# A change to a kernel

A Trainium2 kernel in raw Bass. Each change is traced through the code before it is run; then its result is given, and at the end why.

## The inputs

The reference program's inputs, by name, type and shape:

~~~text
x: float32 [32, 256, 128]
adj: float32 [32, 256, 256]
L0_gnn_w_se: float32 [3, 128]
L0_gnn_b_se: float32 [3]
L0_gnn_conv1_w: float32 [128, 128, 1]
L0_gnn_bn1_g: float32 [128]
L0_gnn_bn1_b: float32 [128]
L0_gnn_bn1_m: float32 [128]
L0_gnn_bn1_v: float32 [128]
L0_gnn_conv2_w: float32 [128, 128, 17]
L0_gnn_bn2_g: float32 [128]
L0_gnn_bn2_b: float32 [128]
L0_gnn_bn2_m: float32 [128]
L0_gnn_bn2_v: float32 [128]
L0_gnn_w_msg: float32 [128, 128]
L0_gnn_b_msg: float32 [128]
L0_gnn_w_ih: float32 [384, 256]
L0_gnn_b_ih: float32 [384]
L0_gnn_w_hh: float32 [384, 128]
L0_gnn_b_hh: float32 [384]
L1_gnn_eps: float32 [1]
L1_gnn_W1: float32 [128, 256]
L1_gnn_b1: float32 [256]
L1_gnn_W2: float32 [256, 128]
L1_gnn_b2: float32 [128]
~~~

## The kernel

This version passes the check below. Parts that the changes do not touch are left out, as marked.

~~~python
import concourse.bass as bass
from concourse import mybir
from contextlib import ExitStack
F32 = mybir.dt.float32
F32R = mybir.dt.float32r
ALU = mybir.AluOpType
ACT = mybir.ActivationFunctionType
BN_EPS = 1e-5
LN_EPS = 1e-5
def build_program(nc, x, adj, w_se, b_se, conv1_w, bn1_g, bn1_b, bn1_m, bn1_v, conv2_w, bn2_g, bn2_b, bn2_m,
                  bn2_v, w_msg, b_msg, w_ih, b_ih, w_hh, b_hh, eps, W1, b1, W2, b2, out):
    B, N, D = x.shape
    HID = W1.shape[1]
    TAPS = conv2_w.shape[2]
    P = 128
    BP = 2
    PAIRS = B // BP
    M = N // 2
    T = BP * N
    TILES = T // P
    PAD = TAPS // 4
    MP = M + 2 * PAD
    EVEN, ODD = (TAPS + 1) // 2, TAPS // 2
    assert D == P and M == P and HID == 2 * P and TAPS == 17 and PAIRS % 2 == 0 and PAIRS >= 4
    SUM = 0
    EVEN_TAP = SUM + ODD
    ODD_TAP = EVEN_TAP + EVEN
    GATE = ODD_TAP + ODD
    BLOCKS = GATE + 9
    FROM_CONV, FROM_NMP, FROM_X = range(3)
    GATE_R, GATE_Z, GATE_N = range(3)
    S_ROWS = 24
    S_PAD = 32
    SW = P + 4
# ... lines 35 to 37 left out
    with ExitStack() as ctx:
        def sb(name, shape, dt=F32):
            return ctx.enter_context(nc.sbuf_tensor(name, shape, dt))
        def sem(name):
            return ctx.enter_context(nc.semaphore(name))
        ps = ctx.enter_context(nc.psum_tensor("ps", [P, 8, 512], F32))
        CA, CB, DA, DB, GR, GNH, GNI, GZ = range(8)
        ident = sb("ident", [P, P])
# ... lines 46 to 58 left out
        gin1_hi = sb("gin1_hi", [P, HID], F32R)
        gin1_lo = sb("gin1_lo", [P, HID], F32R)
        gin2 = sb("gin2", [P, 2, D])
# ... lines 62 to 71 left out
        b1_col = sb("b1_col", [P, 2])
# ... lines 73 to 76 left out
        b2_row = sb("b2_row", [P, D])
        diag = sb("diag", [P, BP, 2, 2, P])
        minus_half = sb("minus_half", [P, TILES])
# ... lines 80 to 82 left out
        xT = [sb(f"xT{k}", [P, T]) for k in range(2)]
# ... lines 84 to 97 left out
        adjT = [sb(f"adjT{k}", [P, BP, 512]) for k in range(2)]
# ... lines 99 to 109 left out
        n_t = sb("n_t", [P, T])
        d = sb("d", [P, T])
        e = sb("e", [P, T])
        yT = sb("yT", [P, T])
        st1 = sb("st1", [P, TILES, 6])
        mean1 = sb("mean1", [P, TILES])
        half1 = sb("half1", [P, TILES])
        sq1 = sb("sq1", [P, TILES])
        var1 = sb("var1", [P, TILES])
        rstd1 = sb("rstd1", [P, TILES])
        shift1 = sb("shift1", [P, TILES])
        neg_mean1 = sb("neg_mean1", [P, TILES])
        x1 = sb("x1", [P, TILES, D])
        x1b = sb("x1b", [P, TILES, D])
        h_hi = sb("h_hi", [P, T], F32R)
        h_lo = sb("h_lo", [P, T], F32R)
        hidden = sb("hidden", [P, 2, T])
        y2 = sb("y2", [P, TILES, D])
        st2 = sb("st2", [P, TILES, 6])
        mean2 = sb("mean2", [P, TILES])
        half2 = sb("half2", [P, TILES])
        sq2 = sb("sq2", [P, TILES])
        var2 = sb("var2", [P, TILES])
        rstd2 = sb("rstd2", [P, TILES])
        shift2 = sb("shift2", [P, TILES])
        neg_mean2 = sb("neg_mean2", [P, TILES])
        out_nat = sb("out_nat", [P, TILES, D])
# ... lines 137 to 165 left out
        gin_split = sem("gin_split")
# ... lines 167 to 170 left out
        out_free = sem("out_free")
# ... lines 172 to 178 left out
        y_turned = sem("y_turned")
        conv2_done = sem("conv2_done")
        xn_done = sem("xn_done")
        agg_done = sem("agg_done")
# ... lines 183 to 185 left out
        hidden0_done = sem("hidden0_done")
        hidden1_done = sem("hidden1_done")
        gin_done = sem("gin_done")
# ... lines 189 to 191 left out
        n_ready = sem("n_ready")
        rows_ready = sem("rows_ready")
        exp_ready = sem("exp_ready")
        x1_ready = sem("x1_ready")
        xc_hi_ready = sem("xc_hi_ready")
        xn_hi_ready = sem("xn_hi_ready")
        h_hi_ready = sem("h_hi_ready")
        hidden_ready = sem("hidden_ready")
        xT_ready = sem("xT_ready")
        h1_ready = sem("h1_ready")
        out_ready = sem("out_ready")
        s_ready = sem("s_ready")
        msg_added = sem("msg_added")
        u_ready = sem("u_ready")
        w_ready = sem("w_ready")
        base_ready = sem("base_ready")
        e_ready = sem("e_ready")
        y_ready = sem("y_ready")
        ln1_stats = sem("ln1_stats")
        ln1_sums = sem("ln1_sums")
        ln1_terms = sem("ln1_terms")
        ln1_var = sem("ln1_var")
# ... lines 214 to 218 left out
        h_ready = sem("h_ready")
# ... lines 220 to 226 left out
        y2_ready = sem("y2_ready")
        ln2_stats = sem("ln2_stats")
        ln2_sums = sem("ln2_sums")
        ln2_terms = sem("ln2_terms")
        ln2_var = sem("ln2_var")
# ... lines 232 to 235 left out
        d_ready = sem("d_ready")
        ln1_rstd = sem("ln1_rstd")
        ln1_shift = sem("ln1_shift")
        x1b_ready = sem("x1b_ready")
        ln2_rstd = sem("ln2_rstd")
        ln2_shift = sem("ln2_shift")
        N_ROWS, N_COLUMNS = 4, 3 + 3 + 2
        block = ctx.enter_context(nc.Block())
        @block.sync
        def _(sp):
            sp.dma_start(x_nat[:], x_pairs[0]).then_inc(x_loaded, 16)
            sp.dma_start(conv1_nat[:], conv1_w.rearrange("o i k -> o (i k)")).then_inc(conv1_loaded, 16)
            for k, vector in enumerate((bn1_v, bn1_g, bn1_b, bn1_m)):
                sp.dma_start(bn[:, 0, k:k + 1], vector.unsqueeze(1)).then_inc(bn_loaded, 16)
            sp.dma_start(msg_nat[:], w_msg).then_inc(msg_loaded, 16)
            sp.dma_start(se_nat[:], w_se).then_inc(msg_loaded, 16)
            sp.dma_start(adj_nat[:], adj_pairs[0]).then_inc(adj_loaded, 16)
            sp.dma_start(gin1[:], W1).then_inc(gin_loaded, 16)
            sp.dma_start(gin2[:], W2.rearrange("(h p) d -> p h d", h=2)).then_inc(gin_loaded, 16)
            def iteration(i, previous, current, following):
                if current and following:
                    sp.wait_ge(x_turned, i + 1)
                    sp.dma_start(x_nat[:], x_pairs[i + 1]).then_inc(x_loaded, 16)
                    sp.wait_ge(adj_turned, i + 1)
                    sp.dma_start(adj_nat[:], adj_pairs[i + 1]).then_inc(adj_loaded, 16)
                if previous:
                    sp.wait_ge(out_ready, i)
                    sp.dma_start(out_pairs[i - 1], out_nat[:].rearrange("p (b q) d -> p b q d", b=BP))\
                        .then_inc(out_free, 16)
            iteration(0, False, True, True)
            with sp.Fori(1, PAIRS - 2, 2) as t:
                iteration(t, True, True, True)
                iteration(t + 1, True, True, True)
            iteration(PAIRS - 1, True, True, False)
            iteration(PAIRS, True, False, False)
            sp.wait_ge(out_free, 16 * (PAIRS + 1))
        @block.gpsimd
        def _(pool):
# ... lines 274 to 288 left out
            pool.wait_ge(bn_var, 1)
            pool.tensor_tensor(bn_r[:], bn_t[:], minus_half[:, 0:2], ALU.pow).then_inc(bn_rsqrt, 1)
            for dst, vector in ((bih, b_ih), (bhh, b_hh), (b1_col, b1)):
                for k in range(vector.shape[0] // P):
# ... lines 293 to 299 left out
            pool.memset(diag[:], 0.0).then_inc(pads_ready, 1)
            def build_lr(n):
                hi, lo = lr[:, :, 0:3], lr[:, :, 6:9]
                pool.wait_ge(s_ready, n)
                pool.tensor_tensor(s_sq[:], s_nat[:], s_nat[:], ALU.mult)
                pool.tensor_tensor(lr[:, :, 12:15], s_nat[:], s_nat[:], ALU.mult)
                pool.tensor_copy(hi, s_nat[:]).then_inc(s_hi_ready, 1)
                pool.wait_ge(s_hi_ready, n)
                pool.tensor_tensor(lo, s_nat[:], hi.bitcast(F32), ALU.subtract)
                pool.tensor_tensor(lr[:, :, 15:18], s_sq[:], lr[:, :, 12:15].bitcast(F32),
                                   ALU.subtract).then_inc(s_lo_ready, 1)
                pool.tensor_copy(lr[:, :, 3:6], hi.bitcast(F32))
                for at in (0, 6):
                    pool.tensor_scalar(lr[:, :, S_PAD + at:S_PAD + at + 3], hi.bitcast(F32), -2.0, 0.0,
                                       ALU.mult, ALU.add)
                pool.wait_ge(s_lo_ready, n)
                pool.tensor_tensor(lr[:, :, S_PAD + 18:S_PAD + 24], lr[:, :, 12:18].bitcast(F32),
                                   zeros[:], ALU.add)
                pool.tensor_copy(lr[:, :, 9:12], lo.bitcast(F32))
                for at in (3, 9):
                    ins = pool.tensor_scalar(lr[:, :, S_PAD + at:S_PAD + at + 3], lo.bitcast(F32), -2.0, 0.0,
                                             ALU.mult, ALU.add)
                ins.then_inc(lr_built, 1)
            def iteration(i, b, previous, current, following):
                if previous:
                    pool.wait_ge(ln1_var, i)
                    pool.tensor_tensor(neg_mean1[:], mean1[:], minus_half[:], ALU.mult)
                    pool.tensor_tensor(rstd1[:], var1[:], minus_half[:], ALU.pow).then_inc(ln1_rstd, 1)
                    pool.wait_ge(ln1_rstd, i)
                    pool.tensor_tensor(shift1[:], neg_mean1[:], rstd1[:], ALU.mult).then_inc(ln1_shift, 1)
                    pool.wait_ge(x1_ready, i)
                    pool.tensor_tensor(x1b[:], x1[:], b2_row[:].unsqueeze(1).to_broadcast([P, TILES, D]),
                                       ALU.add).then_inc(x1b_ready, 1)
                if current:
                    pool.wait_ge(n_ready, i + 1)
                    pool.tensor_tensor(d[:], xT[b][:], n_t[:], ALU.subtract).then_inc(d_ready, 1)
                if following:
                    build_lr(i + 2)
                if previous:
                    pool.wait_ge(ln2_var, i)
                    pool.tensor_tensor(neg_mean2[:], mean2[:], minus_half[:], ALU.mult)
                    pool.tensor_tensor(rstd2[:], var2[:], minus_half[:], ALU.pow).then_inc(ln2_rstd, 1)
                    pool.wait_ge(ln2_rstd, i)
                    pool.tensor_tensor(shift2[:], neg_mean2[:], rstd2[:], ALU.mult).then_inc(ln2_shift, 1)
            iteration(-1, 1, False, False, True)
            pool.wait_ge(gin_loaded, 16 * 2)
            pool.tensor_copy(gin1_hi[:], gin1[:]).then_inc(gin_hi_ready, 1)
            pool.wait_ge(gin_hi_ready, 1)
            pool.tensor_tensor(gin1_lo[:], gin1[:], gin1_hi[:].bitcast(F32), ALU.subtract).then_inc(gin_split, 1)
            pool.wait_ge(rows_loaded, 16 * N_ROWS)
            iteration(0, 0, False, True, True)
            with pool.Fori(1, PAIRS - 2, 2) as t:
                iteration(t, 1, True, True, True)
                iteration(t + 1, 0, True, True, True)
            iteration(PAIRS - 1, 1, True, True, False)
            iteration(PAIRS, 0, True, False, False)
        WAVES = [(2, 0, 4), (3, 4, 4), (4, 8, 4), (5, 12, 4), (6, 16, 4), (7, 20, 4), (2, 24, 4), (4, 28, 4), (5, 32, 2)]
        assert sum(n for _, _, n in WAVES) == BLOCKS
        def waves_to(block_):
            return 1 + max(n for n, (_, first, _) in enumerate(WAVES) if first <= block_)
        @block.scalar
        def _(act):
            act.dma_start(conv2_nat[:], conv2_w).then_inc(conv2_loaded, 16)
            for k, vector in enumerate((bn2_v, bn2_g, bn2_b, bn2_m)):
                act.dma_start(bn[:, 1, k:k + 1], vector.unsqueeze(1)).then_inc(bn_loaded, 16)
            act.dma_start(ih_nat[:], w_ih.rearrange("(g o) i -> o g i", g=3)).then_inc(gates_loaded, 16)
            act.dma_start(hh_nat[:], w_hh.rearrange("(g o) i -> o g i", g=3)).then_inc(gates_loaded, 16)
            def iteration(i, b, previous, current, following):
                if previous:
                    act.wait_ge(ln1_shift, i)
                    for t in range(TILES):
                        ins = act.activation(x1[:, t, :], ps[:, GR, t * P:(t + 1) * P], ACT.Identity,
                                             bias=shift1[:, t:t + 1], scale=rstd1[:, t:t + 1])
                    ins.then_inc(x1_ready, 1)
                if current:
                    act.wait_ge(conv_added, i + 1)
                    act.activation(xc_hi[:], conv_x[:], ACT.Relu).then_inc(xc_hi_ready, 1)
                if previous:
                    act.wait_ge(agg_done, i)
                    act.activation(h_hi[:], ps[:, CA, :], ACT.Copy).then_inc(h_hi_ready, 1)
                if current:
                    act.wait_ge(xn_done, i + 1)
                    act.activation(xn_hi[:], ps[:, GNI, :], ACT.Copy).then_inc(xn_hi_ready, 1)
                if previous:
                    act.wait_ge(hidden0_done, i)
                    act.activation(hidden[:, 0, :], ps[:, DA, :], ACT.Relu, bias=b1_col[:, 0:1])
                    act.wait_ge(hidden1_done, i)
                    act.activation(hidden[:, 1, :], ps[:, DB, :], ACT.Relu, bias=b1_col[:, 1:2])\
                        .then_inc(hidden_ready, 1)
                if following:
                    act.wait_ge(x_turned, i + 2)
                    act.activation(xT[1 - b][:], ps[:, CA, :], ACT.Copy).then_inc(xT_ready, 1)
                if current:
                    if not previous:
                        act.wait_ge(setup_done, 1)
                    act.wait_ge(r_done, i + 1)
                    act.activation(r_t[:], ps[:, GR, :], ACT.Tanh, bias=b_rs[:], scale=0.5).then_inc(r_tanh, 1)
                    act.wait_ge(z_done, i + 1)
                    act.activation(z_t[:], ps[:, GZ, :], ACT.Tanh, bias=b_zs[:], scale=-0.5)\
# ... lines 399 to 409 left out
                if current:
                    act.wait_ge(w_ready, i + 1)
                    act.activation(n_t[:], w[:], ACT.Tanh, bias=bih[:, GATE_N:GATE_N + 1]).then_inc(n_ready, 1)
                if following and not current:
                    act.wait_ge(msgse_turned, 1)
                    act.activation(msgse[:, 0:P + 3], ps[:, CB, 0:P + 3], ACT.Copy).then_inc(msgse_ready, 1)
                    for n in range(6):
                        copy_wave(n)
                if following:
                    act.wait_ge(msg_added, i + 2)
                    act.activation(msg[:], msg_pre[:], ACT.Relu).then_inc(msg_ready, 1)
                    if not current:
                        for n in range(6, len(WAVES)):
                            copy_wave(n)
                    act.wait_ge(lr_turned, i + 2)
                    act.activation(left[:], ps[0:S_ROWS, DB, :], ACT.Copy)
                    act.activation(right[:], ps[S_PAD:S_PAD + S_ROWS, DB, :], ACT.Copy).then_inc(rows_ready, 1)
                    act.wait_ge(dist_done, i + 2)
                    act.activation(expd[:], ps[:, DA:DB + 1, :], ACT.Exp, scale=-1.0).then_inc(exp_ready, 1)
                if previous:
                    act.wait_ge(ln2_shift, i)
                    act.wait_ge(out_free, 16 * i)
                    for t in range(TILES):
                        ins = act.activation(out_nat[:, t, :], y2[:, t, :], ACT.Identity,
                                             bias=shift2[:, t:t + 1], scale=rstd2[:, t:t + 1])
                    ins.then_inc(out_ready, 1)
            def copy_wave(n):
                bank, first, blocks = WAVES[n]
                act.wait_ge(w_turned, n + 1)
                act.activation(w_hi[:, first:first + blocks, :], ps[:, bank, 0:blocks * P], ACT.Copy)\
                    .then_inc(w_hi_ready, 1)
            act.wait_ge(conv1_turned, 1)
            act.activation(conv1_hi[:], ps[:, CB, 0:P], ACT.Copy).then_inc(conv1_hi_ready, 1)
            iteration(-1, 1, False, False, True)
            iteration(0, 0, False, True, True)
            with act.Fori(1, PAIRS - 2, 2) as t:
                iteration(t, 1, True, True, True)
                iteration(t + 1, 0, True, True, True)
            iteration(PAIRS - 1, 1, True, True, False)
            iteration(PAIRS, 0, True, False, False)
        @block.vector
        def _(dve):
            dve.wait_ge(conv1_hi_ready, 1)
            dve.tensor_tensor(conv1_lo[:], ps[:, CB, 0:P], conv1_hi[:].bitcast(F32), ALU.subtract)\
                .then_inc(conv1_split, 1)
            dve.wait_ge(bn_loaded, 16 * 8)
            dve.tensor_scalar(bn_t[:], bn[:, :, 0], BN_EPS, None, ALU.add).then_inc(bn_var, 1)
            def join_halves(i, st, mean, half, sq, var, eps_, sums, terms, done):
                dve.tensor_tensor(mean[:], st[:, :, 1], st[:, :, 4], ALU.add)
                dve.tensor_tensor(half[:], st[:, :, 1], st[:, :, 4], ALU.subtract)
                dve.tensor_tensor(var[:], st[:, :, 2], st[:, :, 5], ALU.add).then_inc(sums, 1)
                dve.wait_ge(sums, i)
                dve.tensor_tensor(sq[:], half[:], half[:], ALU.mult)
                dve.tensor_scalar(var[:], var[:], 1.0 / D, eps_, ALU.mult, ALU.add).then_inc(terms, 1)
                dve.wait_ge(terms, i)
                dve.scalar_tensor_tensor(var[:], sq[:], 0.25, var[:], ALU.mult, ALU.add).then_inc(done, 1)
            def iteration(i, b, previous, current, following):
                if previous:
                    dve.wait_ge(y_turned, i)
                    for t in range(TILES):
                        ins = dve.bn_stats(st1[:, t, :], ps[:, GR, t * P:(t + 1) * P])
                    ins.then_inc(ln1_stats, 1)
                    dve.wait_ge(ln1_stats, i)
                    join_halves(i, st1, mean1, half1, sq1, var1, 4 * LN_EPS, ln1_sums, ln1_terms, ln1_var)
                if current:
                    dve.wait_ge(adj_turned, i + 1)
                    dve.tensor_tensor(amask[:], ps[:, DA:DB + 1, :], expd[:], ALU.mult).then_inc(amask_ready, 1)
                    dve.tensor_tensor(adjT[b][:], ps[:, DA:DB + 1, :],
                                      diag[:].rearrange("c b q p m -> c b (q p m)"), ALU.add)\
                        .then_inc(adjT_ready, 1)
                    dve.wait_ge(conv2_done, i + 1)
                    dve.tensor_tensor(conv_x[:], ps[:, CB, :], base[:].rearrange("c b p m -> c (b p m)"),
                                      ALU.add).then_inc(conv_added, 1)
                    dve.wait_ge(xc_hi_ready, i + 1)
                    dve.scalar_tensor_tensor(xc_lo[:], conv_x[:], 0.0, xc_hi[:].bitcast(F32), ALU.max,
                                             ALU.subtract).then_inc(xc_ready, 1)
                if previous:
                    dve.wait_ge(h_hi_ready, i)
                    dve.tensor_tensor(h_lo[:], ps[:, CA, :], h_hi[:].bitcast(F32), ALU.subtract)\
                        .then_inc(h_ready, 1)
                if current:
                    dve.wait_ge(xn_hi_ready, i + 1)
                    dve.tensor_tensor(xn_lo[:], ps[:, GNI, :], xn_hi[:].bitcast(F32), ALU.subtract)\
                        .then_inc(xn_ready, 1)
                if following:
                    dve.wait_ge(xT_ready, i + 2)
                    dve.tensor_copy(x_hi[:], xT[1 - b][:]).then_inc(x_hi_ready, 1)
                    dve.wait_ge(x_hi_ready, i + 2)
                    dve.tensor_tensor(x_lo[:], xT[1 - b][:], x_hi[:].bitcast(F32), ALU.subtract)\
                        .then_inc(x_ready, 1)
                    if not current:
                        dve.wait_ge(bn_rsqrt, 1)
                        dve.tensor_tensor(bn_scale[:], bn[:, :, 1], bn_r[:], ALU.mult).then_inc(bn_scaled, 1)
                        dve.wait_ge(bn_scaled, 1)
                        dve.tensor_tensor(bn_t[:], bn[:, :, 3], bn_scale[:], ALU.mult).then_inc(bn_mean, 1)
                        dve.wait_ge(bn_mean, 1)
                        dve.tensor_tensor(bn_shift[:], bn[:, :, 2], bn_t[:], ALU.subtract).then_inc(bn_ready, 1)
                        dve.wait_ge(taps_summed, 1)
                        dve.tensor_scalar(sums_nat[:], sums_nat[:], bn_scale[:, 1:2], None, ALU.mult).then_inc(conv2_scaled, 1)
                        dve.tensor_scalar(conv2_nat[:], conv2_nat[:], bn_scale[:, 1:2], None, ALU.mult)\
                            .then_inc(conv2_scaled, 1)
                if current:
                    dve.wait_ge(r_tanh, i + 1)
                    dve.tensor_scalar(r[:], r_t[:], 0.5, 0.5, ALU.mult, ALU.add).then_inc(r_ready, 1)
                    dve.wait_ge(r_ready, i + 1)
                    dve.scalar_tensor_tensor(u[:], ps[:, GNH, :], bhh[:, GATE_N:GATE_N + 1], r[:], ALU.add,
                                             ALU.mult).then_inc(u_ready, 1)
                    dve.wait_ge(n_done, i + 1)
                    dve.wait_ge(u_ready, i + 1)
                    dve.tensor_tensor(w[:], ps[:, GNI, :], u[:], ALU.add).then_inc(w_ready, 1)
                if following:
                    dve.wait_ge(h1_ready, i + 2)
# ... lines 522 to 530 left out
                    dve.tensor_tensor(hs[:, 3, :, 0:MP - 1], hs[:, 0, :, 1:MP], hs[:, 1, :, 0:MP - 1],
                                      ALU.subtract).then_inc(diffs_ready, 1)
                    tiles = ps[:, CB:DB + 1:2, 0:2 * SW].rearrange("c k (t f) -> c k t f", t=2)
                    dve.wait_ge(msg_done, i + 2)
# ... lines 535 to 544 left out
                        .then_inc(msg_added, 1)
                if current:
                    dve.wait_ge(z_tanh, i + 1)
                    dve.wait_ge(d_ready, i + 1)
                    dve.scalar_tensor_tensor(e[:], z_t[:], 1.0, d[:], ALU.add, ALU.mult).then_inc(e_ready, 1)
                    dve.wait_ge(e_ready, i + 1)
                    dve.scalar_tensor_tensor(yT[:], xT[b][:], 4.0, e[:], ALU.mult, ALU.subtract)\
                        .then_inc(y_ready, 1)
                if previous:
                    dve.wait_ge(gin_done, i)
                    dve.wait_ge(x1b_ready, i)
                    dve.tensor_tensor(y2[:], ps[:, DA, :].rearrange("c (t f) -> c t f", t=TILES), x1b[:], ALU.add)\
                        .then_inc(y2_ready, 1)
                    dve.wait_ge(y2_ready, i)
                    for t in range(TILES):
                        ins = dve.bn_stats(st2[:, t, :], y2[:, t, :])
                    ins.then_inc(ln2_stats, 1)
                    dve.wait_ge(ln2_stats, i)
                    join_halves(i, st2, mean2, half2, sq2, var2, LN_EPS, ln2_sums, ln2_terms, ln2_var)
                if following and not current:
                    for n in range(3, 6):
                        split_wave(n)
# ... lines 567 to 574 left out
                if following and not current:
# ... lines 576 to 578 left out
                    dve.tensor_tensor(b_rz[:], bih[:, 0:2], bhh[:, 0:2], ALU.add)
                    dve.tensor_scalar(eps1[:], eps_col[:], 1.0, None, ALU.add).then_inc(bias_summed, 1)
                    dve.wait_ge(bias_summed, 1)
                    dve.tensor_scalar(b_rs[:], b_rz[:, 0:1], 0.5, None, ALU.mult)
                    dve.tensor_scalar(b_zs[:], b_rz[:, 1:2], -0.5, None, ALU.mult).then_inc(setup_done, 1)
                    dve.wait_ge(ident_ready, 1)
                    dve.wait_ge(pads_ready, 2)
# ... lines 586 to 589 left out
                    dve.wait_ge(eps_ready, 1)
            def split_wave(n):
                bank, first, blocks = WAVES[n]
                dve.wait_ge(w_hi_ready, n + 1)
                dve.tensor_tensor(w_lo[:, first:first + blocks, :], ps[:, bank, 0:blocks * P],
                                  w_hi[:, first:first + blocks, :].bitcast(F32), ALU.subtract).then_inc(w_split, 1)
            iteration(-1, 1, False, False, True)
            iteration(0, 0, False, True, True)
            with dve.Fori(1, PAIRS - 2, 2) as t:
                iteration(t, 1, True, True, True)
                iteration(t + 1, 0, True, True, True)
            iteration(PAIRS - 1, 1, True, True, False)
            iteration(PAIRS, 0, True, False, False)
        @block.tensor
        def _(pe):
            def split_product(dst, block_, moving_hi, moving_lo, start, stop):
                pe.matmul(dst, w_hi[:, block_, :], moving_hi, start=start, stop=False)
                pe.matmul(dst, w_hi[:, block_, :], moving_lo, start=False, stop=False)
                return pe.matmul(dst, w_lo[:, block_, :], moving_hi, start=False, stop=stop)
            def parity_conv(dst, blocks, part, first, end):
                for a in range(first, end):
                    ins = split_product(dst, blocks[a], hs_hi[:, part, :, a:a + M], hs_lo[:, part, :, a:a + M],
                                        a == 0, a == len(blocks) - 1)
                return ins
# ... lines 614 to 617 left out
            cb = ps[:, CB, :].rearrange("c (b p m) -> c b p m", b=BP, p=2)
            def turn_wave(n):
                bank, first, blocks = WAVES[n]
                for k in range(blocks):
# ... lines 622 to 632 left out
                        natural = hh_nat[:, g, :] if source == FROM_X else ih_nat[:, g, source * D:(source + 1) * D]
                    ins = pe.transpose(ps[:, bank, k * P:(k + 1) * P], natural, ident[:])
                ins.then_inc(w_turned, 1)
            def iteration(i, b, previous, current, following):
                if current:
                    if not previous:
                        pe.wait_ge(w_split, waves_to(EVEN_TAP))
# ... lines 640 to 652 left out
                        ins = pe.transpose(ps[:, DB, t * P:(t + 1) * P], lr[:, t, :].bitcast(F32), ident[:])
                    ins.then_inc(lr_turned, 1)
                if previous:
                    pe.wait_ge(y_ready, i)
                    for t in range(TILES):
                        ins = pe.transpose(ps[:, GR, t * P:(t + 1) * P], yT[:, t * P:(t + 1) * P], ident[:])
                    ins.then_inc(y_turned, 1)
                if current:
                    parity_conv(cb[:, :, 0, :], even_taps, 1, 4, EVEN)
                    if not previous:
# ... lines 663 to 682 left out
                        pe.wait_ge(w_split, waves_to(BLOCKS - 1))
                    split_product(ps[:, GZ, :], GATE + 3 * FROM_X + GATE_Z, x_hi[:], x_lo[:], True, False)
                    split_product(ps[:, GNH, :], GATE + 3 * FROM_X + GATE_N, x_hi[:], x_lo[:], True, True)
                if previous:
                    pe.wait_ge(x1_ready, i)
                    for k in range(BP):
                        for q in range(2):
                            ins = pe.matmul(ps[:, CA, k * N:(k + 1) * N], x1[:, 2 * k + q, :],
                                            adjT[1 - b][:, k, q * N:(q + 1) * N], start=(q == 0), stop=(q == 1))
                    ins.then_inc(agg_done, 1)
                if current:
                    pe.wait_ge(msg_ready, i + 1)
                    pe.wait_ge(amask_ready, i + 1)
# ... lines 696 to 699 left out
                    ins.then_inc(xn_done, 1)
                    split_product(ps[:, GR, :], GATE + 3 * FROM_X + GATE_R, x_hi[:], x_lo[:], True, False)
                    pe.wait_ge(adjT_ready, i + 1)
                if previous:
                    pe.wait_ge(gin_split, 1)
                    pe.wait_ge(h_ready, i)
                    for h, done in ((0, hidden0_done), (1, hidden1_done)):
                        cols = slice(h * P, (h + 1) * P)
                        pe.matmul(ps[:, DA + h, :], gin1_hi[:, cols], h_hi[:], start=True, stop=False)
                        pe.matmul(ps[:, DA + h, :], gin1_hi[:, cols], h_lo[:], start=False, stop=False)
                        pe.matmul(ps[:, DA + h, :], gin1_lo[:, cols], h_hi[:], start=False, stop=True)\
                            .then_inc(done, 1)
                if following:
                    pe.wait_ge(x_loaded, 16 * (i + 2))
                    for t in range(TILES):
                        ins = pe.transpose(ps[:, CA, t * P:(t + 1) * P], x_nat[:, t // 2, t % 2, :], ident[:])
                    ins.then_inc(x_turned, 1)
                if current:
# ... lines 718 to 722 left out
                    for g, bank, done in ((GATE_R, GR, r_done), (GATE_N, GNI, n_done), (GATE_Z, GZ, z_done)):
                        split_product(ps[:, bank, :], GATE + 3 * FROM_CONV + g, xc_hi[:], xc_lo[:], False, True)\
                            .then_inc(done, 1)
                if following:
                    if not current:
                        pe.wait_ge(conv1_split, 1)
                    pe.wait_ge(x_ready, i + 2)
                    pe.matmul(ps[:, CA, :], conv1_hi[:], x_hi[:], start=True, stop=False)
                    pe.matmul(ps[:, CA, :], conv1_hi[:], x_lo[:], start=False, stop=False)
                    pe.matmul(ps[:, CA, :], conv1_lo[:], x_hi[:], start=False, stop=True).then_inc(conv1_done, 1)
                if previous:
                    pe.wait_ge(hidden_ready, i)
                    for t in range(TILES):
                        for h in range(2):
                            ins = pe.matmul(ps[:, DA, t * P:(t + 1) * P], hidden[:, h, t * P:(t + 1) * P],
                                            gin2[:, h, :], start=(h == 0), stop=(h == 1))
                    ins.then_inc(gin_done, 1)
                if following and not current:
                    pe.wait_ge(msg_loaded, 16 * 2)
                    pe.transpose(ps[:, CB, 0:P], msg_nat[:], ident[:])
                    pe.transpose(ps[:, CB, P:P + 3], se_nat[:], ident[0:3, 0:3]).then_inc(msgse_turned, 1)
                    pe.wait_ge(conv2_scaled, 1)
                    for n in range(2):
# ... lines 746 to 758 left out
            pe.wait_ge(conv1_loaded, 16)
            pe.transpose(ps[:, CB, 0:P], conv1_nat[:], ident[:]).then_inc(conv1_turned, 1)
            iteration(-1, 1, False, False, True)
            iteration(0, 0, False, True, True)
            with pe.Fori(1, PAIRS - 2, 2) as t:
                iteration(t, 1, True, True, True)
                iteration(t + 1, 0, True, True, True)
            iteration(PAIRS - 1, 1, True, True, False)
            iteration(PAIRS, 0, True, False, False)
_INS = ['x', 'adj', 'L0_gnn_w_se', 'L0_gnn_b_se', 'L0_gnn_conv1_w', 'L0_gnn_bn1_g', 'L0_gnn_bn1_b', 'L0_gnn_bn1_m',
        'L0_gnn_bn1_v', 'L0_gnn_conv2_w', 'L0_gnn_bn2_g', 'L0_gnn_bn2_b', 'L0_gnn_bn2_m', 'L0_gnn_bn2_v',
        'L0_gnn_w_msg', 'L0_gnn_b_msg', 'L0_gnn_w_ih', 'L0_gnn_b_ih', 'L0_gnn_w_hh', 'L0_gnn_b_hh',
        'L1_gnn_eps', 'L1_gnn_W1', 'L1_gnn_b1', 'L1_gnn_W2', 'L1_gnn_b2']
def kernel(**inputs):
# ... lines 773 to 778 left out
    for name in _INS:
        a = _np.ascontiguousarray(inputs[name])
        arrays[f"in_{name}_dram"] = a
        args.append(nc.dram_tensor(f"in_{name}_dram", a.shape, _mybir.dt.from_np(a.dtype), kind="ExternalInput").ap())
    shape = tuple(inputs['x'].shape)
    args.append(nc.dram_tensor("out_0_dram", shape, _mybir.dt.float32, kind="ExternalOutput").ap())
# ... lines 785 to 788 left out
~~~

## The check

Each version is built for the chip and then run in the instruction-level simulator with its race detector on. The run must end, and the outputs must be finite and agree with the reference within bounds. A version can fail by a data race, a semaphore race, a deadlock, NaN or inf, wrong values, a read of memory that it has not written, or a refusal by the build. The simulator fills memory that was never written with NaN and refuses most reads of bytes that still belong to an earlier tile. The race detector takes semaphore waits and drains, with what follows from them, as order. Queue order serves between TensorE's matmuls and transposes, except in the row-tile case below; on another engine it does not order a compute instruction's write after an earlier compute instruction's read, whatever the distance. It also counts as data races, when nothing orders them, two engines on one PSUM bank and 32-partition quadrant, reads included; two matmuls from different row tiles of one tiling mode into one bank and quadrant; and two Pool instructions in which different Q7 cores both read or both write the same 16 partitions, the cores being counted from each operand's start partition. A wait on an engine's compute instruction covers its earlier compute instructions. Most reads of SBUF or PSUM bytes last written under another tensor's name are refused, padding included.

## Change 1, to the kernel above

~~~diff
--- before.py
+++ after.py
@@ -205,6 +205,7 @@
         u_ready = sem("u_ready")
         w_ready = sem("w_ready")
         base_ready = sem("base_ready")
+        last_d_ready = sem("last_d_ready")
         e_ready = sem("e_ready")
         y_ready = sem("y_ready")
         ln1_stats = sem("ln1_stats")
@@ -320,27 +321,33 @@
                     ins = pool.tensor_scalar(lr[:, :, S_PAD + at:S_PAD + at + 3], lo.bitcast(F32), -2.0, 0.0,
                                              ALU.mult, ALU.add)
                 ins.then_inc(lr_built, 1)
+            def ln1_scale_shift(n):
+                pool.wait_ge(ln1_var, n)
+                pool.tensor_tensor(neg_mean1[:], mean1[:], minus_half[:], ALU.mult)
+                pool.tensor_tensor(rstd1[:], var1[:], minus_half[:], ALU.pow).then_inc(ln1_rstd, 1)
+                pool.wait_ge(ln1_rstd, n)
+                pool.tensor_tensor(shift1[:], neg_mean1[:], rstd1[:], ALU.mult).then_inc(ln1_shift, 1)
+            def add_b2(n):
+                pool.wait_ge(x1_ready, n)
+                pool.tensor_tensor(x1b[:], x1[:], b2_row[:].unsqueeze(1).to_broadcast([P, TILES, D]),
+                                   ALU.add).then_inc(x1b_ready, 1)
+            def ln2_scale_shift(n):
+                pool.wait_ge(ln2_var, n)
+                pool.tensor_tensor(neg_mean2[:], mean2[:], minus_half[:], ALU.mult)
+                pool.tensor_tensor(rstd2[:], var2[:], minus_half[:], ALU.pow).then_inc(ln2_rstd, 1)
+                pool.wait_ge(ln2_rstd, n)
+                pool.tensor_tensor(shift2[:], neg_mean2[:], rstd2[:], ALU.mult).then_inc(ln2_shift, 1)
             def iteration(i, b, previous, current, following):
                 if previous:
-                    pool.wait_ge(ln1_var, i)
-                    pool.tensor_tensor(neg_mean1[:], mean1[:], minus_half[:], ALU.mult)
-                    pool.tensor_tensor(rstd1[:], var1[:], minus_half[:], ALU.pow).then_inc(ln1_rstd, 1)
-                    pool.wait_ge(ln1_rstd, i)
-                    pool.tensor_tensor(shift1[:], neg_mean1[:], rstd1[:], ALU.mult).then_inc(ln1_shift, 1)
-                    pool.wait_ge(x1_ready, i)
-                    pool.tensor_tensor(x1b[:], x1[:], b2_row[:].unsqueeze(1).to_broadcast([P, TILES, D]),
-                                       ALU.add).then_inc(x1b_ready, 1)
-                if current:
+                    ln1_scale_shift(i)
+                    add_b2(i)
+                if current and following:
                     pool.wait_ge(n_ready, i + 1)
                     pool.tensor_tensor(d[:], xT[b][:], n_t[:], ALU.subtract).then_inc(d_ready, 1)
                 if following:
                     build_lr(i + 2)
-                if previous:
-                    pool.wait_ge(ln2_var, i)
-                    pool.tensor_tensor(neg_mean2[:], mean2[:], minus_half[:], ALU.mult)
-                    pool.tensor_tensor(rstd2[:], var2[:], minus_half[:], ALU.pow).then_inc(ln2_rstd, 1)
-                    pool.wait_ge(ln2_rstd, i)
-                    pool.tensor_tensor(shift2[:], neg_mean2[:], rstd2[:], ALU.mult).then_inc(ln2_shift, 1)
+                if previous and following:
+                    ln2_scale_shift(i)
             iteration(-1, 1, False, False, True)
             pool.wait_ge(gin_loaded, 16 * 2)
             pool.tensor_copy(gin1_hi[:], gin1[:]).then_inc(gin_hi_ready, 1)
@@ -352,7 +359,11 @@
                 iteration(t, 1, True, True, True)
                 iteration(t + 1, 0, True, True, True)
             iteration(PAIRS - 1, 1, True, True, False)
-            iteration(PAIRS, 0, True, False, False)
+            ln1_scale_shift(PAIRS)
+            ln2_scale_shift(PAIRS - 1)
+            pool.wait_ge(y2_ready, PAIRS - 1)
+            add_b2(PAIRS)
+            ln2_scale_shift(PAIRS)
         WAVES = [(2, 0, 4), (3, 4, 4), (4, 8, 4), (5, 12, 4), (6, 16, 4), (7, 20, 4), (2, 24, 4), (4, 28, 4), (5, 32, 2)]
         assert sum(n for _, _, n in WAVES) == BLOCKS
         def waves_to(block_):
@@ -364,28 +375,41 @@
                 act.dma_start(bn[:, 1, k:k + 1], vector.unsqueeze(1)).then_inc(bn_loaded, 16)
             act.dma_start(ih_nat[:], w_ih.rearrange("(g o) i -> o g i", g=3)).then_inc(gates_loaded, 16)
             act.dma_start(hh_nat[:], w_hh.rearrange("(g o) i -> o g i", g=3)).then_inc(gates_loaded, 16)
+            def ln1_apply(n):
+                act.wait_ge(ln1_shift, n)
+                for t in range(TILES):
+                    ins = act.activation(x1[:, t, :], ps[:, GR, t * P:(t + 1) * P], ACT.Identity,
+                                         bias=shift1[:, t:t + 1], scale=rstd1[:, t:t + 1])
+                ins.then_inc(x1_ready, 1)
+            def agg_hi(n):
+                act.wait_ge(agg_done, n)
+                act.activation(h_hi[:], ps[:, CA, :], ACT.Copy).then_inc(h_hi_ready, 1)
+            def gin_relu(n):
+                act.wait_ge(hidden0_done, n)
+                act.activation(hidden[:, 0, :], ps[:, DA, :], ACT.Relu, bias=b1_col[:, 0:1])
+                act.wait_ge(hidden1_done, n)
+                act.activation(hidden[:, 1, :], ps[:, DB, :], ACT.Relu, bias=b1_col[:, 1:2])\
+                    .then_inc(hidden_ready, 1)
+            def ln2_apply(n):
+                act.wait_ge(ln2_shift, n)
+                act.wait_ge(out_free, 16 * n)
+                for t in range(TILES):
+                    ins = act.activation(out_nat[:, t, :], y2[:, t, :], ACT.Identity,
+                                         bias=shift2[:, t:t + 1], scale=rstd2[:, t:t + 1])
+                ins.then_inc(out_ready, 1)
             def iteration(i, b, previous, current, following):
                 if previous:
-                    act.wait_ge(ln1_shift, i)
-                    for t in range(TILES):
-                        ins = act.activation(x1[:, t, :], ps[:, GR, t * P:(t + 1) * P], ACT.Identity,
-                                             bias=shift1[:, t:t + 1], scale=rstd1[:, t:t + 1])
-                    ins.then_inc(x1_ready, 1)
+                    ln1_apply(i)
                 if current:
                     act.wait_ge(conv_added, i + 1)
                     act.activation(xc_hi[:], conv_x[:], ACT.Relu).then_inc(xc_hi_ready, 1)
-                if previous:
-                    act.wait_ge(agg_done, i)
-                    act.activation(h_hi[:], ps[:, CA, :], ACT.Copy).then_inc(h_hi_ready, 1)
+                if previous and following:
+                    agg_hi(i)
                 if current:
                     act.wait_ge(xn_done, i + 1)
                     act.activation(xn_hi[:], ps[:, GNI, :], ACT.Copy).then_inc(xn_hi_ready, 1)
-                if previous:
-                    act.wait_ge(hidden0_done, i)
-                    act.activation(hidden[:, 0, :], ps[:, DA, :], ACT.Relu, bias=b1_col[:, 0:1])
-                    act.wait_ge(hidden1_done, i)
-                    act.activation(hidden[:, 1, :], ps[:, DB, :], ACT.Relu, bias=b1_col[:, 1:2])\
-                        .then_inc(hidden_ready, 1)
+                if previous and following:
+                    gin_relu(i)
                 if following:
                     act.wait_ge(x_turned, i + 2)
                     act.activation(xT[1 - b][:], ps[:, CA, :], ACT.Copy).then_inc(xT_ready, 1)
@@ -426,13 +450,8 @@
                     act.activation(right[:], ps[S_PAD:S_PAD + S_ROWS, DB, :], ACT.Copy).then_inc(rows_ready, 1)
                     act.wait_ge(dist_done, i + 2)
                     act.activation(expd[:], ps[:, DA:DB + 1, :], ACT.Exp, scale=-1.0).then_inc(exp_ready, 1)
-                if previous:
-                    act.wait_ge(ln2_shift, i)
-                    act.wait_ge(out_free, 16 * i)
-                    for t in range(TILES):
-                        ins = act.activation(out_nat[:, t, :], y2[:, t, :], ACT.Identity,
-                                             bias=shift2[:, t:t + 1], scale=rstd2[:, t:t + 1])
-                    ins.then_inc(out_ready, 1)
+                if previous and following:
+                    ln2_apply(i)
             def copy_wave(n):
                 bank, first, blocks = WAVES[n]
                 act.wait_ge(w_turned, n + 1)
@@ -446,7 +465,13 @@
                 iteration(t, 1, True, True, True)
                 iteration(t + 1, 0, True, True, True)
             iteration(PAIRS - 1, 1, True, True, False)
-            iteration(PAIRS, 0, True, False, False)
+            agg_hi(PAIRS - 1)
+            gin_relu(PAIRS - 1)
+            ln1_apply(PAIRS)
+            ln2_apply(PAIRS - 1)
+            agg_hi(PAIRS)
+            gin_relu(PAIRS)
+            ln2_apply(PAIRS)
         @block.vector
         def _(dve):
             dve.wait_ge(conv1_hi_ready, 1)
@@ -463,14 +488,30 @@
                 dve.tensor_scalar(var[:], var[:], 1.0 / D, eps_, ALU.mult, ALU.add).then_inc(terms, 1)
                 dve.wait_ge(terms, i)
                 dve.scalar_tensor_tensor(var[:], sq[:], 0.25, var[:], ALU.mult, ALU.add).then_inc(done, 1)
+            def ln1_statistics(n):
+                dve.wait_ge(y_turned, n)
+                for t in range(TILES):
+                    ins = dve.bn_stats(st1[:, t, :], ps[:, GR, t * P:(t + 1) * P])
+                ins.then_inc(ln1_stats, 1)
+                dve.wait_ge(ln1_stats, n)
+                join_halves(n, st1, mean1, half1, sq1, var1, 4 * LN_EPS, ln1_sums, ln1_terms, ln1_var)
+            def agg_lo(n):
+                dve.wait_ge(h_hi_ready, n)
+                dve.tensor_tensor(h_lo[:], ps[:, CA, :], h_hi[:].bitcast(F32), ALU.subtract).then_inc(h_ready, 1)
+            def ln2_statistics(n):
+                dve.wait_ge(gin_done, n)
+                dve.wait_ge(x1b_ready, n)
+                dve.tensor_tensor(y2[:], ps[:, DA, :].rearrange("c (t f) -> c t f", t=TILES), x1b[:], ALU.add)\
+                    .then_inc(y2_ready, 1)
+                dve.wait_ge(y2_ready, n)
+                for t in range(TILES):
+                    ins = dve.bn_stats(st2[:, t, :], y2[:, t, :])
+                ins.then_inc(ln2_stats, 1)
+                dve.wait_ge(ln2_stats, n)
+                join_halves(n, st2, mean2, half2, sq2, var2, LN_EPS, ln2_sums, ln2_terms, ln2_var)
             def iteration(i, b, previous, current, following):
                 if previous:
-                    dve.wait_ge(y_turned, i)
-                    for t in range(TILES):
-                        ins = dve.bn_stats(st1[:, t, :], ps[:, GR, t * P:(t + 1) * P])
-                    ins.then_inc(ln1_stats, 1)
-                    dve.wait_ge(ln1_stats, i)
-                    join_halves(i, st1, mean1, half1, sq1, var1, 4 * LN_EPS, ln1_sums, ln1_terms, ln1_var)
+                    ln1_statistics(i)
                 if current:
                     dve.wait_ge(adj_turned, i + 1)
                     dve.tensor_tensor(amask[:], ps[:, DA:DB + 1, :], expd[:], ALU.mult).then_inc(amask_ready, 1)
@@ -483,10 +524,8 @@
                     dve.wait_ge(xc_hi_ready, i + 1)
                     dve.scalar_tensor_tensor(xc_lo[:], conv_x[:], 0.0, xc_hi[:].bitcast(F32), ALU.max,
                                              ALU.subtract).then_inc(xc_ready, 1)
-                if previous:
-                    dve.wait_ge(h_hi_ready, i)
-                    dve.tensor_tensor(h_lo[:], ps[:, CA, :], h_hi[:].bitcast(F32), ALU.subtract)\
-                        .then_inc(h_ready, 1)
+                if previous and following:
+                    agg_lo(i)
                 if current:
                     dve.wait_ge(xn_hi_ready, i + 1)
                     dve.tensor_tensor(xn_lo[:], ps[:, GNI, :], xn_hi[:].bitcast(F32), ALU.subtract)\
@@ -545,22 +584,18 @@
                         .then_inc(msg_added, 1)
                 if current:
                     dve.wait_ge(z_tanh, i + 1)
-                    dve.wait_ge(d_ready, i + 1)
+                    if following:
+                        dve.wait_ge(d_ready, i + 1)
+                    else:
+                        dve.wait_ge(n_ready, i + 1)
+                        dve.tensor_tensor(d[:], xT[b][:], n_t[:], ALU.subtract).then_inc(last_d_ready, 1)
+                        dve.wait_ge(last_d_ready, 1)
                     dve.scalar_tensor_tensor(e[:], z_t[:], 1.0, d[:], ALU.add, ALU.mult).then_inc(e_ready, 1)
                     dve.wait_ge(e_ready, i + 1)
                     dve.scalar_tensor_tensor(yT[:], xT[b][:], 4.0, e[:], ALU.mult, ALU.subtract)\
                         .then_inc(y_ready, 1)
-                if previous:
-                    dve.wait_ge(gin_done, i)
-                    dve.wait_ge(x1b_ready, i)
-                    dve.tensor_tensor(y2[:], ps[:, DA, :].rearrange("c (t f) -> c t f", t=TILES), x1b[:], ALU.add)\
-                        .then_inc(y2_ready, 1)
-                    dve.wait_ge(y2_ready, i)
-                    for t in range(TILES):
-                        ins = dve.bn_stats(st2[:, t, :], y2[:, t, :])
-                    ins.then_inc(ln2_stats, 1)
-                    dve.wait_ge(ln2_stats, i)
-                    join_halves(i, st2, mean2, half2, sq2, var2, LN_EPS, ln2_sums, ln2_terms, ln2_var)
+                if previous and following:
+                    ln2_statistics(i)
                 if following and not current:
                     for n in range(3, 6):
                         split_wave(n)
@@ -599,7 +634,12 @@
                 iteration(t, 1, True, True, True)
                 iteration(t + 1, 0, True, True, True)
             iteration(PAIRS - 1, 1, True, True, False)
-            iteration(PAIRS, 0, True, False, False)
+            agg_lo(PAIRS - 1)
+            ln1_statistics(PAIRS)
+            ln2_statistics(PAIRS - 1)
+            agg_lo(PAIRS)
+            dve.wait_ge(out_ready, PAIRS - 1)
+            ln2_statistics(PAIRS)
         @block.tensor
         def _(pe):
             def split_product(dst, block_, moving_hi, moving_lo, start, stop):
@@ -633,6 +673,34 @@
                         natural = hh_nat[:, g, :] if source == FROM_X else ih_nat[:, g, source * D:(source + 1) * D]
                     ins = pe.transpose(ps[:, bank, k * P:(k + 1) * P], natural, ident[:])
                 ins.then_inc(w_turned, 1)
+            def turn_y(n):
+                pe.wait_ge(y_ready, n)
+                for t in range(TILES):
+                    ins = pe.transpose(ps[:, GR, t * P:(t + 1) * P], yT[:, t * P:(t + 1) * P], ident[:])
+                ins.then_inc(y_turned, 1)
+            def aggregate(n, b):
+                pe.wait_ge(x1_ready, n)
+                for k in range(BP):
+                    for q in range(2):
+                        ins = pe.matmul(ps[:, CA, k * N:(k + 1) * N], x1[:, 2 * k + q, :],
+                                        adjT[b][:, k, q * N:(q + 1) * N], start=(q == 0), stop=(q == 1))
+                ins.then_inc(agg_done, 1)
+            def gin_hidden(n):
+                pe.wait_ge(gin_split, 1)
+                pe.wait_ge(h_ready, n)
+                for h, done in ((0, hidden0_done), (1, hidden1_done)):
+                    cols = slice(h * P, (h + 1) * P)
+                    pe.matmul(ps[:, DA + h, :], gin1_hi[:, cols], h_hi[:], start=True, stop=False)
+                    pe.matmul(ps[:, DA + h, :], gin1_hi[:, cols], h_lo[:], start=False, stop=False)
+                    pe.matmul(ps[:, DA + h, :], gin1_lo[:, cols], h_hi[:], start=False, stop=True)\
+                        .then_inc(done, 1)
+            def gin_out(n):
+                pe.wait_ge(hidden_ready, n)
+                for t in range(TILES):
+                    for h in range(2):
+                        ins = pe.matmul(ps[:, DA, t * P:(t + 1) * P], hidden[:, h, t * P:(t + 1) * P],
+                                        gin2[:, h, :], start=(h == 0), stop=(h == 1))
+                ins.then_inc(gin_done, 1)
             def iteration(i, b, previous, current, following):
                 if current:
                     if not previous:
@@ -653,10 +721,7 @@
                         ins = pe.transpose(ps[:, DB, t * P:(t + 1) * P], lr[:, t, :].bitcast(F32), ident[:])
                     ins.then_inc(lr_turned, 1)
                 if previous:
-                    pe.wait_ge(y_ready, i)
-                    for t in range(TILES):
-                        ins = pe.transpose(ps[:, GR, t * P:(t + 1) * P], yT[:, t * P:(t + 1) * P], ident[:])
-                    ins.then_inc(y_turned, 1)
+                    turn_y(i)
                 if current:
                     parity_conv(cb[:, :, 0, :], even_taps, 1, 4, EVEN)
                     if not previous:
@@ -683,13 +748,10 @@
                         pe.wait_ge(w_split, waves_to(BLOCKS - 1))
                     split_product(ps[:, GZ, :], GATE + 3 * FROM_X + GATE_Z, x_hi[:], x_lo[:], True, False)
                     split_product(ps[:, GNH, :], GATE + 3 * FROM_X + GATE_N, x_hi[:], x_lo[:], True, True)
-                if previous:
+                if previous and following:
+                    aggregate(i, 1 - b)
+                elif previous:
                     pe.wait_ge(x1_ready, i)
-                    for k in range(BP):
-                        for q in range(2):
-                            ins = pe.matmul(ps[:, CA, k * N:(k + 1) * N], x1[:, 2 * k + q, :],
-                                            adjT[1 - b][:, k, q * N:(q + 1) * N], start=(q == 0), stop=(q == 1))
-                    ins.then_inc(agg_done, 1)
                 if current:
                     pe.wait_ge(msg_ready, i + 1)
                     pe.wait_ge(amask_ready, i + 1)
@@ -700,15 +762,8 @@
                     ins.then_inc(xn_done, 1)
                     split_product(ps[:, GR, :], GATE + 3 * FROM_X + GATE_R, x_hi[:], x_lo[:], True, False)
                     pe.wait_ge(adjT_ready, i + 1)
-                if previous:
-                    pe.wait_ge(gin_split, 1)
-                    pe.wait_ge(h_ready, i)
-                    for h, done in ((0, hidden0_done), (1, hidden1_done)):
-                        cols = slice(h * P, (h + 1) * P)
-                        pe.matmul(ps[:, DA + h, :], gin1_hi[:, cols], h_hi[:], start=True, stop=False)
-                        pe.matmul(ps[:, DA + h, :], gin1_hi[:, cols], h_lo[:], start=False, stop=False)
-                        pe.matmul(ps[:, DA + h, :], gin1_lo[:, cols], h_hi[:], start=False, stop=True)\
-                            .then_inc(done, 1)
+                if previous and following:
+                    gin_hidden(i)
                 if following:
                     pe.wait_ge(x_loaded, 16 * (i + 2))
                     for t in range(TILES):
@@ -730,13 +785,8 @@
                     pe.matmul(ps[:, CA, :], conv1_hi[:], x_hi[:], start=True, stop=False)
                     pe.matmul(ps[:, CA, :], conv1_hi[:], x_lo[:], start=False, stop=False)
                     pe.matmul(ps[:, CA, :], conv1_lo[:], x_hi[:], start=False, stop=True).then_inc(conv1_done, 1)
-                if previous:
-                    pe.wait_ge(hidden_ready, i)
-                    for t in range(TILES):
-                        for h in range(2):
-                            ins = pe.matmul(ps[:, DA, t * P:(t + 1) * P], hidden[:, h, t * P:(t + 1) * P],
-                                            gin2[:, h, :], start=(h == 0), stop=(h == 1))
-                    ins.then_inc(gin_done, 1)
+                if previous and following:
+                    gin_out(i)
                 if following and not current:
                     pe.wait_ge(msg_loaded, 16 * 2)
                     pe.transpose(ps[:, CB, 0:P], msg_nat[:], ident[:])
@@ -764,7 +814,13 @@
                 iteration(t, 1, True, True, True)
                 iteration(t + 1, 0, True, True, True)
             iteration(PAIRS - 1, 1, True, True, False)
-            iteration(PAIRS, 0, True, False, False)
+            aggregate(PAIRS - 1, 0)
+            turn_y(PAIRS)
+            gin_hidden(PAIRS - 1)
+            gin_out(PAIRS - 1)
+            aggregate(PAIRS, 1)
+            gin_hidden(PAIRS)
+            gin_out(PAIRS)
 _INS = ['x', 'adj', 'L0_gnn_w_se', 'L0_gnn_b_se', 'L0_gnn_conv1_w', 'L0_gnn_bn1_g', 'L0_gnn_bn1_b', 'L0_gnn_bn1_m',
         'L0_gnn_bn1_v', 'L0_gnn_conv2_w', 'L0_gnn_bn2_g', 'L0_gnn_bn2_b', 'L0_gnn_bn2_m', 'L0_gnn_bn2_v',
         'L0_gnn_w_msg', 'L0_gnn_b_msg', 'L0_gnn_w_ih', 'L0_gnn_b_ih', 'L0_gnn_w_hh', 'L0_gnn_b_hh',
~~~

### Trace

1. Hunks in order.
 - A semaphore `last_d_ready` is added.
 - Pool: three helpers. `d` runs there only with `current and following`, LN2 only with `previous and following`. The tail becomes ln1(PAIRS), ln2(PAIRS-1), wait `y2_ready`, add_b2(PAIRS), ln2(PAIRS).
 - ACT: four helpers. agg_hi, gin_relu and ln2_apply are skipped at i = PAIRS-1. The new tail touches CA, DA, DB, GR, x1, y2 and out_nat.
 - DVE: three helpers. The last `d` is computed here. The tail touches CA, GR, DA, y2, and waits `out_ready`.
 - PE: four helpers. At PAIRS-1 aggregate, gin_hidden and gin_out are skipped and only a `x1_ready` wait stays. The tail is aggregate(PAIRS-1, 0), turn_y(PAIRS), gin_hidden, gin_out, aggregate(PAIRS, 1), gin_hidden, gin_out.

2. Trips, taking PAIRS = 4: iterations -1, 0, then the loop with t = 1 (1 and 2), then 3, then the tail. Iterations -1 to 2 have either no `previous` or both flags true, so their instruction streams equal the old ones. Only iteration 3 and the tail differ. Call the stages S3 (n = 3) and S4 (n = 4). Lines inside iteration are partly left out; the verdict rests on the printed ones.

3. adjT parity. The old S3 aggregate ran at i = 3, b = 1, reading `adjT[1 - b]`, which is adjT[0]. The new call is `aggregate(PAIRS - 1, 0)`. Iteration 3 writes adjT[1], so adjT[0] survives. S4 reads adjT[1], as the old iteration(4, 0) did. PE has waited `adjT_ready` 4. The values match.

4. Does the deferral remove a wait that iteration 3 needs on PE? GR is rewritten by `split_product(ps[:, GR, :], ..., True, False)` after ACT's ln1_apply(3) read it. `elif previous: pe.wait_ge(x1_ready, i)` retains that order. The `h_ready` 3 wait is gone, but iteration 0 runs the current path with no such wait. The gate accumulations need xc and xn data, whose waits cannot have lived in the removed block. CA is not written in iteration 3 by any printed line.

5. The last `d`. Pool made it under `d_ready` 4; now DVE waits `n_ready` 4, writes d, increments `last_d_ready` and waits 1. The old d was written by Pool (`d_ready` 3 was waited on DVE) and read by DVE's e operation (`e_ready` 3 was waited). Both hazards close. xT[1] is not rewritten, since following is false. Both inputs are SBUF tensors starting at partition 0, so the different-quadrant hang in the Trainium skill's VectorE page has no foothold. Using a separate semaphore keeps increments from two engines off `d_ready`.

6. Progress through the tail, followed event by event.
 - DVE finishes iteration 3: y_ready = 4. No wait there needs a skipped stage: z_tanh, n_ready and n_done come from current work only.
 - PE aggregate(3): x1_ready 3 is met, agg_done = 3. turn_y(4): y_turned = 4.
 - ACT agg_hi(3), then DVE agg_lo(3): h_ready = 3. PE gin_hidden(3). ACT gin_relu(3): hidden_ready = 3. PE gin_out(3): gin_done = 3.
 - DVE ln1_statistics(4): ln1_var = 4. Pool: ln1_shift = 4. ACT ln1_apply(4): x1_ready = 4.
 - DVE ln2_statistics(3) has gin_done 3 and x1b_ready 3 (made in Pool's iteration 3): y2_ready = 3, ln2_var = 3. Pool: ln2_shift = 3, then add_b2(4): x1b_ready = 4.
 - ACT ln2_apply(3) waits `out_free` 48, the same target as before. SP stores after out_ready 3.
 - PE aggregate(4), ACT agg_hi(4), DVE agg_lo(4), gin_hidden(4), gin_relu(4), gin_out(4). DVE's out_ready 3 comes from an ACT group ahead of agg_hi(4). Then LN2(4) follows.
 Is there a cycle, with ACT placing ln2_apply(3) before agg_hi(4)? That LN2 depends on gin_out(3), which PE issues before aggregate(4). No cycle. SP's iteration 3 waits only for out_ready 3, and iteration 4 for 4; its final 16*(PAIRS+1) total is unchanged.

7. PSUM banks in the tail.
 - CA: aggregate(4) overwrites what ACT agg_hi(3) and DVE agg_lo(3) read. PE waited `h_ready` 3 in gin_hidden(3), and h_ready follows h_hi_ready. Closed.
 - GR: turn_y(4) waits y_ready 4. DVE's e waited z_tanh 4, an ACT instruction after the r tanh read of GR. DVE statistics finish before ln1_var, hence before ACT's ln1_apply(4). Closed.
 - DA: could gin_hidden(4) overwrite it while DVE's y2 add for S3 reads it? Nothing waits on y2_ready in PE. Yet `agg_lo(PAIRS)` stands after `ln2_statistics(PAIRS - 1)` on DVE, so h_ready 4 covers that read by the check's rule on earlier instructions.
 - DB: ACT's read for hidden1(3) precedes hidden_ready 3, which gin_out(3) waited.
 - DA and DB before gin_hidden(3): the amask and adjT reads precede adjT_ready 4.

8. x1 reuse. ACT ln1_apply(4) overwrites x1. PE's read in aggregate(3) is covered by ACT's agg_done 3 wait in agg_hi(3). Pool's add_b2(3) is covered because ln1_shift 4 is a later Pool increment.
 x1b reuse: add_b2(4) writes it after `pool.wait_ge(y2_ready, PAIRS - 1)`, and DVE's add is its only reader. That wait also follows x1b_ready 3.

9. LN1 scratch. DVE rewrites mean1 and var1 after y_turned 4. PE had waited x1_ready 3, which ACT gave after ln1_shift 3, so Pool's reads and ACT's reads of rstd1 and shift1 are done. That chain reaches Pool's new writes through ln1_var 4. Within join_halves, sums and terms are waited with n = 4.

10. LN2 scratch is the tightest place, two stages running back to back. For S3, DVE writes y2 after h_hi_ready 3, an ACT instruction later than ln2_apply(2). For S4, `dve.wait_ge(out_ready, PAIRS - 1)` precedes the y2 write, so ACT's y2 reads are over. out_ready 3 follows ln2_shift 3, so Pool's reads of mean2 and var2 are over too. Pool writes rstd2 and shift2 for S4 after ln2_var 4, behind the same wait. DVE's own reads of st2 and sq2 are covered by ln2_sums and by ln2_var through Pool and ACT.

11. h_hi, h_lo and hidden. agg_hi(4) waits agg_done 4, a PE instruction after gin_hidden(3) and after PE's h_ready 3 wait, so the PE and DVE readers are finished. h_lo inherits this through h_hi_ready 4. hidden is rewritten after hidden0_done 4, later than gin_out(3) on PE. out_nat for S4 is guarded by out_free 64.

12. Remaining items. Pool's new order has no operand with a shifted start partition, so each Q7 core keeps its own partitions; the rstd to shift pair still waits ln2_rstd and ln1_rstd. All helpers are defined before their calls. gin_hidden(4) starts with `start=True` in both banks after earlier groups are complete, so accumulation bits are renewed, as the Trainium skill's PSUM page requires. No memory grows.

13. Weighing. No count is missed and no value changes. The riskiest new access is DVE's y2, mean2 and var2 rewrite for the last pair, closed by `dve.wait_ge(out_ready, PAIRS - 1)`. Next is PE's DA overwrite, closed by agg_lo(PAIRS) following the y2 add. The forecast is a pass, with residual doubt only from the left-out parts of iteration.

Verdict before the run: it passes the check (chance of passing: 90 in 100).

### Result

The version passed the check.

## Why change 1 passed

A near version failed with a data race:

~~~text
PsumBankConflict: PSUM bank conflict (core 0): PE WRITE(ps) and the earlier Activation READ(ps) both use PSUM bank 4, partitions 0-31, and nothing orders them: the earlier instruction is Activation instruction #363 and engine PE is only synchronized with Activation instructions through #355.
Prior Instruction I-456 : ACT Activation out=[dt.float32@x1_set+384:[[512, 128], [1, 128]]] in=[dt.float32@ps_set+2432:[[4096, 128], [1, 128]], dt.float32@shift1_set+3:[[4, 128], [1, 1]], dt.float32@rstd1_set+3:[[4, 128], [1, 1]], 0] func=ActivationFunctionType.Identity  update:S[x1_ready]++1
[cut]
~~~

From that version to this one:

~~~diff
--- before.py
+++ after.py
@@ -751,4 +751,6 @@
                 if previous and following:
                     aggregate(i, 1 - b)
+                elif previous:
+                    pe.wait_ge(x1_ready, i)
                 if current:
                     pe.wait_ge(msg_ready, i + 1)
~~~

The place that could most easily have broken is PSUM bank GR in `iteration(PAIRS - 1, 1, True, True, False)`. ACT's `ln1_apply` reads `ps[:, GR, ...]` into x1. PE later overwrites the bank with `split_product(ps[:, GR, :], GATE + 3 * FROM_X + GATE_R, ..., True, False)`. Before the change, the wait at the head of the aggregation block ordered the two. The change moves that aggregation to the tail, and `elif previous:` with `pe.wait_ge(x1_ready, i)` keeps the wait.

The near version lacks those two lines. Its message names a PE write and an Activation read in bank 4, which is GR. The read has output `x1_set+384` and update `x1_ready`: it is the last of `ln1_apply`'s four activations, with input offset 2432 = 4 * 512 + 384. PE was synchronized only through Activation #355, against #363. The PE instruction is cut from the message; it is likely the gate product above.

The deciding rule is in the check and the message: two engines on one bank and quadrant need an order. The Trainium skill's PSUM page agrees that overlapping accesses collide on trn2. Neither version was run on a chip.

In the tail, `dve.wait_ge(out_ready, PAIRS - 1)` protects y2. `agg_lo(PAIRS)` placed after `ln2_statistics(PAIRS - 1)` protects DA. Versions without these orders were not run.

The trace in hindsight. The forecast was right. Step 4 decided it: it names the GR rewrite after `ln1_apply(3)` and closes it with the retained `x1_ready` wait, exactly the pair the near version exposes. Step 13 ranked y2 and DA as riskier and left GR out. Step 4 partly rested on a guess: "cannot have lived in the removed block" and the comparison with iteration 0 infer waits in left-out PE lines. Its claim that CA is not written in iteration 3 rests on printed lines only. The pass settles the doubt about those waits for this check, and with it the tail's order and the adjT parity.

To carry over. When a block is moved out of one iteration into a tail, list the waits at its head and check which later instructions in that iteration relied on them, above all writes to a PSUM bank another engine read just before.
